# A change to a kernel

A Trainium2 kernel in raw Bass. Each change is traced through the code before it is run; then its result is given, and at the end why.

## The inputs

From the reference program:

~~~python
kernel_name = 'mk_perceiver_d1_seqx_r8_8704a6'
~~~

The reference program's inputs, by name, type and shape:

~~~text
x: float32 [1, 64, 256]
ctx_2048: float32 [1, 6272, 256]
L0_xattn_Wq: float32 [256, 256]
L0_xattn_Wk: float32 [256, 256]
L0_xattn_Wv: float32 [256, 256]
L0_attn_wq_codes: float32 [256, 2048]
L0_attn_wq_scales: float32 [8, 2048]
L0_attn_bq: float32 [2048]
L0_attn_wk_codes: float32 [256, 2048]
L0_attn_wk_scales: float32 [8, 2048]
L0_attn_bk: float32 [2048]
L0_attn_wv_codes: float32 [256, 2048]
L0_attn_wv_scales: float32 [8, 2048]
L0_attn_bv: float32 [2048]
L0_attn_wo_codes: float32 [2048, 256]
L0_attn_wo_scales: float32 [64, 256]
L0_attn_bo: float32 [256]
L0_ffn_gate_w: float32 [8, 256]
L0_ffn_gate_bias: float32 [8]
L0_ffn_shared_gw: float32 [704, 256]
L0_ffn_shared_dw: float32 [256, 352]
L0_ffn_up_w: float32 [8, 352, 256]
L0_ffn_down_w: float32 [8, 256, 176]
~~~

## The kernel

This version passes the check below. Parts that the changes do not touch are left out, as marked.

~~~python
from contextlib import ExitStack
import concourse.bass as bass
from concourse import mybir
F32 = mybir.dt.float32
F32R = mybir.dt.float32r
F16 = mybir.dt.float16
U32 = mybir.dt.uint32
ACT = mybir.ActivationFunctionType
ALU = mybir.AluOpType
AX_X = mybir.AxisListType.X
P = 128
N = 64
D = 256
DC = D // P
M = 6272
T = M // P
XH, XD = 32, 8
PAIRS = XH // 2
TERMS = 3
ROWS = TERMS * XD
RT = P // 4
KC = XH * RT // P
RG = P // RT
VW = 2 * XD + 1
CT = 32
CG = P // CT
HALF = N * XH // 2
SH, SD = 16, 128
HJ = SH // 2
HB = HJ // 2
FEAT = SH * SD
QB = 32
WS = 1024
RING = 4
NSL = DC * FEAT // WS
NB = D // QB
NQKV = 3 * NSL
UNITS = 4 * NSL
EARLY, LATE = 3, 14
# ... lines 40 to 54 stand in the diff
    def __init__(self, i, c):
        self.i, self.c = i, c
    def ahead(self, k):
        return Tile(self.i, self.c + k)
    def exists(self):
        return self.i is not None or 0 <= self.c < T
    def slot(self, n):
        return self.c % n
    def count(self, per=1, plus=0):
        at = per * self.c + plus
# ... lines 65 to 78 stand in the diff
    for c in range(LOOP1, LAST + 1):
        body(Tile(None, c))
def wait(engine, semaphore, count):
    if count is not None:
        engine.wait_ge(semaphore, count)
def perceiver(nc, x, ctx_t, xwq, xwkv, codes, scales, wo_scales, qkv_bias, bo, gate_w, gate_bias,
              up_w, down_w, eye, expert_ids, out):
    with ExitStack() as stack:
        def sb(name, shape, dt=F32):
            return stack.enter_context(nc.sbuf_tensor(name, shape, dt))
# ... lines 89 to 91 left out
        def ready(name):
            if name not in once:
                once[name] = sem(name)
            return once[name]
# ... lines 96 to 99 left out
        eps_rms = sb("eps_rms", [P, 1])
        x_sb = sb("x_sb", [N, D])
        wq_sb = sb("wq_sb", [P, DC, D])
        wkv_f = sb("wkv_f", [P, DC, 2 * D])
        wkv_hi = sb("wkv_hi", [P, DC, 2 * D], F32R)
        wkv_lo = sb("wkv_lo", [P, DC, 2 * D], F32R)
        w_all = sb("w_all", [P, 4 * NSL, WS])
        s_ring = sb("s_ring", [P, RING, WS // DC])
        bias_t = sb("bias_t", [SD, 3, SH])
        bo_sb = sb("bo_sb", [N, D])
# ... lines 110 to 132 stand in the diff
        mv = sb("mv", [N, 2])
        rs = sb("rs", [N, 4])
        q_f = sb("q_f", [N, D])
        q_sq = sb("q_sq", [N, D])
        q_ss = sb("q_ss", [N, 3, XH])
        q_n = sb("q_n", [N, D])
        q_room = sb("q_room", [N, XH, RT], F16)
        o_sb = sb("o_sb", [P, CG * P])
        o_den = sb("o_den", [N, 2, PAIRS])
        o_cat = sb("o_cat", [N, PAIRS, 2, XD])
        x1 = sb("x1", [N, D])
        x1b, x2 = q_f, q_sq
        qk_sb = room[:, 0:FEAT].rearrange("p (w s n) -> p w s n", w=2, s=2)
        v_tok = room[:, FEAT:FEAT + 1024]
        pT = room[:, 3072:3584].rearrange("p (i m) -> p i m", m=P)
# ... lines 148 to 160 left out
        g_m1 = sb("g_m1", [P, E])
        g_m = sb("g_m", [P, E])
        g_w = sb("g_w", [P, E])
        g_sum = sb("g_sum", [P, 2])
        g_we = sb("g_we", [P, E // 2])
# ... lines 166 to 172 stand in the diff
        ps_qkT = [[ps[:, 6, :], ps[:, 0, :]], [ps[:, 7, :], ps[:, 1, :]]]
        ps_v = [ps[:, 4, :], ps[:, 5, :]]
        ps_s = [ps[:, 2 + s, 0:2 * P] for s in range(2)]
        ps_pT = [ps[:, 6 + s, 0:2 * P] for s in range(2)]
        ps_oTh = [[ps[:, 2 * s + b, 0:HB * N].rearrange("p (j n) -> p j n", n=N) for b in range(2)] for s in range(2)]
        ps_wo, ps_down = ps[:, 7, 0:D], ps[:, 6, 0:D]
        ctx_in = [sem(f"ctx_in{k}") for k in range(4)]
        ctx_hi_done, ctx_lo_done = sem("ctx_hi_done"), sem("ctx_lo_done")
        kv_mm, sq_done, ss_done = sem("kv_mm"), sem("sq_done"), sem("ss_done")
        ln_done, r_done, kn_done = sem("ln_done"), sem("r_done"), sem("kn_done")
        k1_done, k2_done, v_done = sem("k1_done"), sem("k2_done"), sem("v_done")
        keys_in = [sem(f"keys_in{k}") for k in range(4)]
        scores_mm, exp_done, pv_done = sem("scores_mm"), sem("exp_done"), sem("pv_done")
        unit_in = [sem(f"unit_in{u}") for u in range(UNITS)]
        unit_done = sem("unit_done")
        qk_mm, v_mm, q_out, k_out, v_out = sem("qk_mm"), sem("v_mm"), sem("q_out"), sem("k_out"), sem("v_out")
# ... lines 189 to 197 left out
        def key_part(tile, a):
            return key_parts(tile)[:, :, a, :]
        block = stack.enter_context(nc.Block())
        @block.sync
        def _(sp):
            sp.dma_start(x_sb[:], x).then_inc(ready("x_in"), 16)
            sp.dma_start(wkv_f[:, 1], xwkv[:, 1]).then_inc(ready("wkv_in1"), 16)
            def load(t):
                if t >= 4:
                    sp.wait_ge(ctx_hi_done, t - 3)
                    sp.wait_ge(ctx_lo_done, t - 3)
                sp.dma_start(ctx_f[:, t % 4], ctx_t[t]).then_inc(ctx_in[t % 4], 16)
            def turn(t):
                sp.wait_ge(k2_done, t + 1)
                if t >= 4:
                    sp.wait_ge(scores_mm, t - 3)
                rows = k12[:, t % 4].rearrange("p h w -> p (h w)")
                sp.dma_start_transpose(kT[:, t % 4], rows).then_inc(keys_in[t % 4], 16)
            def load_codes(u, half):
                cols = slice(half * 512, (half + 1) * 512)
                sp.dma_start(w_all[:, u, cols], codes[:, u, cols]).then_inc(unit_in[u], 16)
            def load_scales(u):
                if u < NQKV:
                    if u >= RING:
                        sp.wait_ge(unit_done, u - RING + 1)
                    sp.dma_start(s_ring[:, u % RING], scales[u].unsqueeze(0).to_broadcast(
                        [P // NB, NB, 512])).then_inc(unit_in[u], 16)
                else:
                    k = DC * (u % 2)
                    sp.wait_ge(unit_done, u - 1 if u >= LATE else NQKV - RING + k + DC)
# ... lines 228 to 241 stand in the diff
                if EARLY <= u < LATE and piece == 2:
                    load_scales(u)
# ... lines 244 to 271 stand in the diff
        @block.gpsimd
        def _(pool):
            pool.memset(zeros[:], 0.0).then_inc(ready("zeros"), 1)
            pool.memset(q_room[:, :, ROWS:RT], 0.0).then_inc(ready("pads"), 1)
            pool.memset(k12[:, :, :, ROWS:RT], 0.0).then_inc(ready("pads"), 1)
            pool.memset(v_sb[:, :, :, VW - 1], 1.0).then_inc(ready("v_ones"), 1)
            pool.wait_ge(ready("eye_in"), 16)
            nc.gpsimd.tensor_copy(ident16[:], ident[:]).then_inc(ready("ident16"), 1)
            def dequantise(u, piece):
                if piece == 0:
                    pool.wait_ge(unit_in[u], 3 * 16)
                w = w_all[:, u].rearrange("p (c n) -> p c n", c=DC)
                if u < NQKV:
                    scale = s_ring[:, u % RING].unsqueeze(1).to_broadcast([P, DC, WS // DC])
                else:
                    scale = s_ring[:, DC * (u % 2):DC * (u % 2) + DC]
                lo, hi = THIRDS[piece]
# ... lines 289 to 308 stand in the diff
            for u in range(LATE, UNITS):
                for piece in range(len(THIRDS)):
                    dequantise(u, piece)
        def layernorm_act(act, name):
            act.wait_ge(ready(name + "_stats"), 2)
            nc.scalar.activation(rs[:, 0:1], mv[:, 1:2], ACT.Ln, bias=eps_ln[0:N]).then_inc(ready(name + "_ln"), 1)
            act.wait_ge(ready(name + "_ln"), 1)
            nc.scalar.activation(rs[:, 1:2], rs[:, 0:1], ACT.Exp, scale=-0.5).then_inc(ready(name + "_r"), 1)
        @block.scalar
        def _(act):
# ... lines 319 to 321 left out
            act.dma_start(ctx_f[:, 0], ctx_t[0]).then_inc(ctx_in[0], 16)
            act.wait_ge(ready("eps_set"), 2)
            layernorm_act(act, "ln1")
            def rounded_weights(c):
                act.wait_ge(ready(f"wkv_in{c}"), 16)
                nc.scalar.activation(wkv_hi[:, c], wkv_f[:, c], ACT.Copy).then_inc(ready(f"wkv_hi{c}"), 1)
            rounded_weights(0)
            act.wait_ge(ctx_in[0], 16)
            nc.scalar.activation(ctx_hi[:, 0], ctx_f[:, 0], ACT.Copy).then_inc(ctx_hi_done, 1)
            rounded_weights(1)
            def queries_copied():
                act.wait_ge(ready("q_mm"), 1)
                nc.scalar.activation(q_f[:], ps[0:N, 0, 0:D], ACT.Copy).then_inc(ready("q_copied"), 1)
                act.wait_ge(ready("q_copied"), 1)
                nc.scalar.activation(q_sq[:], q_f[:], ACT.Square).then_inc(ready("q_sq"), 1)
            def queries_rms():
                act.wait_ge(ready("q_ss"), 1)
                nc.scalar.activation(q_ss[:, 1], q_ss[:, 0], ACT.Ln, bias=eps_rms[0:N],
# ... lines 340 to 373 stand in the diff
                nc.scalar.activation(qk_sb[:, 0, s], ps_qk[0][s], ACT.Copy).then_inc(q_out, 1)
                act.wait_ge(qk_mm, 2 * s + 2)
                nc.scalar.activation(qk_sb[:, 1, s], ps_qk[1][s], ACT.Copy).then_inc(k_out, 1)
            for s in range(2):
                pairs = slice(2 * s, 2 * s + 2)
                act.wait_ge(att_shifted, s + 1)
                nc.scalar.activation(s_p[:, pairs], s_p[:, pairs], ACT.Exp, scale=float(SD) ** -0.5).then_inc(att_exp, 1)
                act.wait_ge(v_mm, s + 1)
                nc.scalar.activation(v_tok[:, s * 512:(s + 1) * 512], ps_v[s], ACT.Copy).then_inc(v_out, 1)
                act.wait_ge(pT_mm, s + 1)
                nc.scalar.activation(pT[:, pairs], ps_pT[s].rearrange("p (i m) -> p i m", m=P),
                                     ACT.Copy).then_inc(pT_out, 1)
            layernorm_act(act, "ln3")
            act.wait_ge(ready("gate_mm"), 1)
            nc.scalar.activation(g_sc[:], ps[:, 6, 0:E], ACT.Sigmoid).then_inc(ready("gate_scores"), 1)
            def hidden_out(r):
                act.wait_ge(hT_mm, r + 1)
                nc.scalar.activation(heT[:, r], ps[0:HC, r, 0:2 * P].rearrange("p (s m) -> p s m", s=2),
                                     ACT.Copy).then_inc(hT_out, 1)
            for r in range(NR):
                act.wait_ge(up_mm, r + 1)
                nc.scalar.activation(sig[:, r], ps[:, r, 0:H], ACT.Sigmoid).then_inc(sig_done, 1)
# ... lines 396 to 399 left out
        def layernorm_dve(dve, name, src):
# ... lines 401 to 409 left out
            nc.vector.tensor_scalar(rs[:, 3:4], rs[:, 2:3], rs[:, 1:2], rs[:, 1:2], ALU.mult,
                                    ALU.mult).then_inc(newton, 1)
            dve.wait_ge(newton, 2)
            nc.vector.tensor_scalar(rs[:, 2:3], rs[:, 3:4], -0.5, 1.5, ALU.mult, ALU.add).then_inc(newton, 1)
            dve.wait_ge(newton, 3)
            nc.vector.tensor_scalar(rs[:, 3:4], rs[:, 2:3], rs[:, 1:2], None, ALU.mult).then_inc(newton, 1)
            dve.wait_ge(newton, 4)
            nc.vector.tensor_scalar(h_sb[:].rearrange("p (c r b) -> p b c r", c=DC, b=NB),
                                    src.rearrange("p (b c r) -> p b c r", b=NB, c=DC), mv[:, 0:1], rs[:, 3:4],
                                    ALU.subtract, ALU.mult).then_inc(ready(name + "_h"), 1)
        @block.vector
        def _(dve):
            nc.vector.memset(eps_ln[:], LN_EPS).then_inc(ready("eps_set"), 1)
# ... lines 423 to 435 stand in the diff
                nc.vector.tensor_reduce(q_ss[:, 0], q_sq[:].rearrange("p (h d) -> p h d", d=XD), AX_X,
                                        ALU.add).then_inc(ready("q_ss"), 1)
            def queries_split():
                dve.wait_ge(ready("q_r"), 1)
                nc.vector.scalar_tensor_tensor(
                    qn, q_f[:].rearrange("p (h d) -> p h d", d=XD), float(XD) ** -0.5,
                    q_ss[:, 2].unsqueeze(2).to_broadcast([N, XH, XD]), ALU.mult, ALU.mult).then_inc(
                    ready("q_n"), 1)
                dve.wait_ge(ready("q_n"), 1)
                for a in (0, 2):
                    nc.vector.tensor_copy(q_parts[:, :, a, :], qn).then_inc(ready("q_parts"), 1)
                dve.wait_ge(ready("q_parts"), 2)
                nc.vector.tensor_tensor(q_parts[:, :, 1, :], qn, q_parts[:, :, 0, :],
                                        ALU.subtract).then_inc(ready("q_parts"), 1)
            def queries_placed():
# ... lines 451 to 510 stand in the diff
            dve.wait_ge(ready("o_den"), 1)
            for h in range(2):
                nc.vector.tensor_tensor(
                    o_cat[:, :, h, :].rearrange("p (c f) d -> p f c d", f=2),
                    ps_oT[:, h, :, h * XD:(h + 1) * XD].rearrange("p (f c) d -> p f c d", f=2),
                    o_den[:, h].rearrange("p (f c) -> p f c", f=2).unsqueeze(3).to_broadcast([N, 2, KC, XD]),
                    ALU.mult).then_inc(ready("o_cat"), 1)
# ... lines 518 to 525 left out
            nc.vector.tensor_copy(hT[:], ps[:, 5, 0:DC * N].rearrange("p (c n) -> p c n", c=DC)).then_inc(
# ... lines 527 to 534 left out
            def shifted(s):
# ... lines 536 to 540 left out
                nc.vector.tensor_tensor(s_p[:, pairs], sc, s_max[:, pairs].unsqueeze(3).to_broadcast([P, 2, 2, N]),
                                        ALU.subtract).then_inc(att_shifted, 1)
# ... lines 543 to 614 left out
        def _(pe):
            def transpose_h(name):
                pe.wait_ge(ready(name + "_h"), 1)
                for c in range(DC):
                    last = nc.tensor.transpose(ps[:, 5, c * N:(c + 1) * N], h_sb[:, c * P:(c + 1) * P],
                                               ident[0:N, 0:N])
                last.then_inc(ready(name + "_hT_mm"), 1)
            def keep_busy(n, bank=3):
                for _ in range(n):
                    nc.tensor.matmul(ps[:, bank, :], zeros[:, 0:P], zeros[:], start=True, stop=True, skip_group_check=True)
            def contract(dst, rhs, **flags):
                for c in range(DC):
                    last = nc.tensor.matmul(dst, hT[:, c, :], rhs(c), start=(c == 0), stop=(c == DC - 1))
# ... lines 628 to 633 left out
            def queries_mm():
                pe.wait_ge(ready("wq_in"), 16)
                pe.wait_ge(ready("ln1_hT"), 1)
                contract(ps[0:N, 0, 0:D], lambda c: wq_sb[:, c, :]).then_inc(ready("q_mm"), 1)
            def queries_turned():
                pe.wait_ge(ready("q_parts"), 3)
                pe.wait_ge(ready("ident16"), 1)
                pe.wait_ge(ready("pads"), 2)
                flat = q_room[:].rearrange("p r w -> p (r w)")
                for c in range(KC):
                    last = nc.tensor.transpose(ps[:, 1, :].bitcast(F16)[:, c * N:(c + 1) * N],
                                               flat[:, c * P:(c + 1) * P], ident16[0:N, 0:N])
                last.then_inc(ready("qT_mm"), 1)
            def scores(t):
                if t.i is None and t.c == 0:
# ... lines 649 to 697 stand in the diff
                    at = g * P + h * N
                    last = nc.tensor.transpose(ps[0:N, h, g * P:(g + 1) * P], o_sb[:, at:at + N], ident[:])
            last.then_inc(ready("oT_cross"), 1)
            keep_busy(16)
# ... lines 702 to 708 stand in the diff
                                                w_all[:, 3 * (2 * b + s) + w, c * 512:(c + 1) * 512],
                                                start=(c == 0), stop=(c == DC - 1), skip_group_check=True)
                return last
            def turn_heads(w, s, copied, done):
                pe.wait_ge(copied, s + 1)
                for j in range(HB):
                    last = nc.tensor.transpose(ps_qkT[w][s][:, j * P:(j + 1) * P],
                                               qk_sb[:, w, s, j * SD:(j + 1) * SD], ident[:])
                last.then_inc(done, 1)
            def attend(s):
                pe.wait_ge(biased, 2 * s + 2)
                for j in range(s * HB, (s + 1) * HB):
                    a, i = j % 2, j // 2 % 2
                    for b in range(2):
                        at = (2 * i + b) * N
                        last = nc.tensor.matmul(ps_s[s][a * N:(a + 1) * N, at:at + N], qkT[:, 0, j, b],
                                                qkT[:, 1, j, b], start=True, stop=True, skip_group_check=True)
                last.then_inc(att_mm, 1)
            def turn_probs(s):
                pe.wait_ge(att_p, s + 1)
                for i in range(2):
                    last = nc.tensor.transpose(ps_pT[s][:, i * P:(i + 1) * P],
                                               s_p[:, 2 * s + i].rearrange("p b k -> p (b k)"), ident[:])
                last.then_inc(pT_mm, 1)
            def weigh(s):
                pe.wait_ge(v_out, s + 1)
                pe.wait_ge(pT_out, s + 1)
                for j in range(s * HB, (s + 1) * HB):
                    a, i = j % 2, j // 2
                    for b in range(2):
                        last = nc.tensor.matmul(ps_oTh[s][b][:, j % HB], v_tok[b * N:(b + 1) * N, j * SD:(j + 1) * SD],
                                                pT[b * N:(b + 1) * N, i, a * N:(a + 1) * N], start=True, stop=True,
                                                skip_group_check=True)
                last.then_inc(oT_mm, 1)
            wo = w_all[:, NQKV:].rearrange("p s (h n) -> p (s h) n", n=D)
            def join_heads(s):
                pe.wait_ge(oT_out, 2 * s + 2)
                for j in range(s * HB, (s + 1) * HB):
                    for b in range(2):
# ... lines 748 to 767 stand in the diff
            pe.wait_ge(pT_out, 2)
            pe.wait_ge(unit_done, UNITS)
            join_heads(0)
            join_heads(1).then_inc(ready("wo_mm"), 1)
            keep_busy(13)
            transpose_h("ln3")
            pe.wait_ge(ready("ln3_hT"), 1)
            for a in range(2):
                for c in range(DC):
                    last = nc.tensor.matmul(ps[a * N:(a + 1) * N, 6, 0:E], hT[:, c, :], gate_sb[:, c, :],
                                            start=(c == 0), stop=(c == DC - 1), skip_group_check=True)
            last.then_inc(ready("gate_mm"), 1)
            pe.wait_ge(ready("up_in"), NR * 16)
            def go_up(r):
                for c in range(DC):
                    for a in range(2):
                        last = nc.tensor.matmul(ps[a * N:(a + 1) * N, r, 0:2 * H], hT[:, c, :], up_sb[:, c, r, a],
                                                start=(c == 0), stop=(c == DC - 1), skip_group_check=True)
                last.then_inc(up_mm, 1)
            def turn_hidden(r):
                pe.wait_ge(hid_done, r + 1)
                for s in range(2):
                    last = nc.tensor.transpose(ps[0:HC, r, s * P:(s + 1) * P], hid[:, r, s * HC:(s + 1) * HC], ident[:])
                last.then_inc(hT_mm, 1)
            def go_down(r):
                pe.wait_ge(hT_out, r + 1)
                for s in range(2):
                    for a in range(2):
                        last = nc.tensor.matmul(ps_down[a * N:(a + 1) * N], heT[:, r, s, a * N:(a + 1) * N],
# ... lines 797 to 869 left out
~~~

## The check

Each version is built for the chip and then run in the instruction-level simulator with its race detector on. The run must end, and the outputs must be finite and agree with the reference within bounds. A version can fail by a data race, a semaphore race, a deadlock, NaN or inf, wrong values, a read of memory that it has not written, or a refusal by the build. The simulator fills memory that was never written with NaN and refuses most reads of bytes that still belong to an earlier tile. The race detector takes semaphore waits and drains, with what follows from them, as order. Queue order serves between TensorE's matmuls and transposes, except in the row-tile case below; on another engine it does not order a compute instruction's write after an earlier compute instruction's read, whatever the distance. It also counts as data races, when nothing orders them, two engines on one PSUM bank and 32-partition quadrant, reads included; two matmuls from different row tiles of one tiling mode into one bank and quadrant; and two Pool instructions in which different Q7 cores both read or both write the same 16 partitions, the cores being counted from each operand's start partition. A wait on an engine's compute instruction covers its earlier compute instructions. Most reads of SBUF or PSUM bytes last written under another tensor's name are refused, padding included.

## Change 1, to the kernel above

~~~diff
--- before.py
+++ after.py
@@ -40,15 +40,16 @@
 E, TOPK, H, HS = 8, 2, 176, 352
 HC = H // 2
 NR = E // 2 + 1
-U = 8
-PROJ, KV, TR, PV = 5, 4, 3, -1
-FIRST, LAST = -(PROJ + 1), T - PV
-HEAD = KV
-LOOP0 = 1 - PV
-ITERS = (T - PROJ - 1 - LOOP0) // U
+U = 12
+SPLIT, PROJ, KEYS = 7, 5, 4
+FIRST, LAST = -1, T
+HEAD = 4
+LOOP0 = 3
+ITERS = (T - SPLIT - LOOP0) // U
 LOOP1 = LOOP0 + ITERS * U
-LAG = 7
-DEQ_AT = [3 * u + 3 * max(0, u - NQKV + 1) for u in range(LATE)]
+BANKS, VALUES, PROBS = 3, 12, 3
+LOADED = 10
+DEQ_AT = [2 + 3 * u + (1, 2)[u - NQKV] if u >= NQKV else 2 + 3 * u for u in range(LATE)]
 THIRDS = ((0, 172), (172, 344), (344, 512))
 LN_EPS, RMS_EPS = 1e-5, 1e-6
 class Tile:
@@ -65,14 +66,21 @@
         if self.i is None:
             return at if at > 0 else None
         return self.i * (U * per) + at
+    def is_odd(self):
+        return self.c % 2 == 1
+    def batch(self, plus=0):
+        if self.i is None and self.c < 2:
+            return self.c + 1 + plus if self.c + 1 + plus > 0 else None
+        at = self.c // 2 + 2 + plus
+        if self.i is None:
+            return at if at > 0 else None
+        return self.i * (U // 2) + at
     def landed(self):
         n = (self.c // 4 + 1) * 16
         return n if self.i is None else self.i * (16 * U // 4) + n
-def steps(engine, body, after):
+def steps(engine, body):
     for c in range(FIRST, LOOP0):
         body(Tile(None, c))
-        if c in after:
-            after[c]()
     with engine.Fori(0, ITERS) as i:
         for j in range(U):
             body(Tile(i, LOOP0 + j))
@@ -110,23 +118,23 @@
         gate_sb = sb("gate_sb", [P, DC, E])
         gb_sb = sb("gb_sb", [P, E])
         up_sb = sb("up_sb", [P, DC, NR, 2, 2 * H])
-        dn_sb = sb("dn_sb", [HC, NR, 2, 2, D])
         ctx_f = sb("ctx_f", [P, 4, DC, P])
         ctx_hi = sb("ctx_hi", [P, 2, DC, P], F32R)
         ctx_lo = sb("ctx_lo", [P, 2, DC, P], F32R)
         k_sq = sb("k_sq", [P, 2, D])
-        k_ss = sb("k_ss", [P, 2, XH])
-        k_ln = sb("k_ln", [P, 2, XH])
-        k_r = sb("k_r", [P, 2, XH])
+        k_ss = sb("k_ss", [P, 2, 2, XH])
+        k_ln = sb("k_ln", [P, 2, 2, XH])
+        k_r = sb("k_r", [P, 2, 2, XH])
         k_n = sb("k_n", [P, 2, D])
         k12 = sb("k12", [P, 4, XH, RT], F16)
-        v_flat = sb("v_flat", [P, 8 * PAIRS * VW])
-        v_sb = v_flat[:].rearrange("p (s r v) -> p s r v", s=8, r=PAIRS)
+        late = sb("late", [P, NR * 4 * D])
+        dn_sb = late[0:HC, :].rearrange("p (r a s d) -> p r a s d", r=NR, a=2, s=2)
+        v_sb = late[:, 0:VALUES * PAIRS * VW].rearrange("p (s r v) -> p s r v", s=VALUES, r=PAIRS)
         kT = sb("kT", [P, 4, KC, P], F16)
         qT = sb("qT", [P, KC, N], F16)
         zeros = sb("zeros", [P, 512], F16)
-        room = sb("room", [P, 4 * HALF])
-        probs = room[:, 0:4 * HALF].rearrange("p (s g n) -> p s g n", s=2, g=RG)
+        room = sb("room", [P, PROBS * 2 * HALF])
+        probs = room[:].rearrange("p (s g n) -> p s g n", s=PROBS, g=RG)
         h_sb = sb("h_sb", [N, D])
         hT = sb("hT", [P, DC, N])
         bn = sb("bn", [N, 6])
@@ -166,7 +174,7 @@
         sig, act_g, hid = (room[:, k * NR * H:(k + 1) * NR * H].rearrange("p (r n) -> p r n", n=H) for k in range(3))
         heT = room[0:HC, 3 * NR * H:3 * NR * H + 2 * NR * P].rearrange("p (r s m) -> p r s m", r=NR, s=2)
         ps = stack.enter_context(nc.psum_tensor("ps", [P, 8, 512], F32))
-        ps_kv = [ps[:, 4, :], ps[:, 5, :]]
+        ps_kv = [ps[:, 4, :], ps[:, 5, :], ps[:, 7, :]]
         ps_o = ps[:, 6, :]
         ps_oT = ps[0:N, 0:2, :].rearrange("p s (r v) -> p s r v", v=CT)
         ps_qk = [[ps[:, 0, :], ps[:, 2, :]], [ps[:, 1, :], ps[:, 3, :]]]
@@ -228,14 +236,12 @@
                     sp.dma_start(s_ring[:, k:k + DC].rearrange("p c n -> p (c n)"),
                                  wo_scales[u - NQKV].unsqueeze(0).to_broadcast(
                                      [QB, P // QB, WS])).then_inc(unit_in[u], 16)
-            def load_early(t):
-                u = t - (LAG - EARLY)
-                if u >= 0:
-                    for half in range(2):
-                        load_codes(u, half)
-                    load_scales(u)
-            def load_piece(t):
-                u, piece = divmod(t - LAG, 4)
+            def load_unit(u):
+                for half in range(2):
+                    load_codes(u, half)
+                load_scales(u)
+            def load_piece(p):
+                u, piece = divmod(p, 4)
                 u += EARLY
                 if EARLY <= u < LATE and piece < 2:
                     load_codes(u, piece)
@@ -244,28 +250,41 @@
                 if u < EARLY + len(small) and piece == 3:
                     dst, src = small[u - EARLY]
                     sp.dma_start(dst, src).then_inc(ready("small_in"), 16)
-            def load_round(r):
+            def load_up(r):
                 sp.dma_start(up_sb[:, :, r], up_w[:, :, r]).then_inc(ready("up_in"), 16)
+            def load_down(r):
                 sp.dma_start(dn_sb[:, r], down_w[:, r]).then_inc(ready("down_in"), 16)
             small = ((bias_t[:], qkv_bias), (bo_sb[:], bo.to_broadcast([N, D])), (gate_sb[:], gate_w),
                      (gb_sb[:], gate_bias.to_broadcast([P, E])), (iota[:], expert_ids))
             sp.dma_start(wq_sb[:], xwq).then_inc(ready("wq_in"), 16)
-            load(1)
-            for t in range(2, T + LAG):
-                if t >= LAG:
-                    turn(t - LAG)
-                if t < T:
-                    load(t)
-                if t < LAG:
-                    load_early(t)
-                else:
-                    load_piece(t)
+            for t in range(1, 5):
+                load(t)
+            load_unit(0)
+            load(5)
+            load(6)
+            turn(0)
+            load_unit(1)
+            load(7)
+            load(8)
+            turn(1)
+            load_unit(2)
+            turn(2)
+            turn(3)
+            for a in range(-1, T - PROJ, 2):
+                for k in range(2):
+                    if a + LOADED + k < T:
+                        load(a + LOADED + k)
+                    load_piece(a + 1 + k)
+                for k in range(2):
+                    if a + PROJ + k < T:
+                        turn(a + PROJ + k)
             for u in range(LATE, UNITS):
-                for half in range(2):
-                    load_codes(u, half)
-                load_scales(u)
+                load_unit(u)
             for r in range(NR):
-                load_round(r)
+                load_up(r)
+            sp.wait_ge(pv_done, T)
+            for r in range(NR):
+                load_down(r)
             sp.wait_ge(ready("y"), 1)
             sp.dma_start(out, x_sb[:]).then_inc(ready("out_written"), 16)
             sp.wait_ge(ready("out_written"), 16)
@@ -289,20 +308,32 @@
                 done = nc.gpsimd.tensor_tensor(w[:, :, lo:hi], w[:, :, lo:hi], scale[:, :, lo:hi], ALU.mult)
                 if piece == len(THIRDS) - 1:
                     done.then_inc(unit_done, 1)
+            def context_low(k):
+                t = Tile(None, k)
+                pool.wait_ge(ctx_hi_done, k + 1)
+                nc.gpsimd.tensor_tensor(ctx_lo[:, t.slot(2)], ctx_f[:, t.slot(4)],
+                                        ctx_hi[:, t.slot(2)].bitcast(F32), ALU.subtract).then_inc(ctx_lo_done, 1)
+            def keys_low(k):
+                t = Tile(None, k)
+                pool.wait_ge(k1_done, k + 1)
+                nc.gpsimd.tensor_tensor(key_part(t, 2), k_n[:, t.slot(2)].rearrange("p (h d) -> p h d", d=XD),
+                                        key_part(t, 0), ALU.subtract).then_inc(k2_done, 1)
+            context_low(0)
+            context_low(1)
+            context_low(2)
+            keys_low(0)
+            context_low(3)
+            context_low(4)
+            keys_low(1)
+            context_low(5)
+            keys_low(2)
+            keys_low(3)
             for c in range(FIRST, LAST + 1):
-                t = Tile(None, c)
-                split, keys = t.ahead(PROJ + 1), t.ahead(TR)
-                if split.exists():
-                    wait(pool, ctx_hi_done, split.count(plus=1))
-                    nc.gpsimd.tensor_tensor(ctx_lo[:, split.slot(2)], ctx_f[:, split.slot(4)],
-                                            ctx_hi[:, split.slot(2)].bitcast(F32),
-                                            ALU.subtract).then_inc(ctx_lo_done, 1)
-                if keys.exists():
-                    wait(pool, k1_done, keys.count(plus=1))
-                    nc.gpsimd.tensor_tensor(
-                        key_part(keys, 2),
-                        k_n[:, keys.slot(2)].rearrange("p (h d) -> p h d", d=XD),
-                        key_part(keys, 0), ALU.subtract).then_inc(k2_done, 1)
+                for k in range(2):
+                    if c % 2 == 1 and c + SPLIT + k < T:
+                        context_low(c + SPLIT + k)
+                    if c % 2 == 0 and c + KEYS + k < T:
+                        keys_low(c + KEYS + k)
                 for u, first in enumerate(DEQ_AT):
                     if first <= c < first + len(THIRDS):
                         dequantise(u, c - first)
@@ -340,34 +371,59 @@
                                      scale=1.0 / XD).then_inc(ready("q_ln"), 1)
                 act.wait_ge(ready("q_ln"), 1)
                 nc.scalar.activation(q_ss[:, 2], q_ss[:, 1], ACT.Exp, scale=-0.5).then_inc(ready("q_r"), 1)
-            def exps(t, half):
+            def squares(r):
+                wait(act, kv_mm, r.count(plus=1))
+                wait(act, ss_done, r.count(plus=-1))
+                nc.scalar.activation(k_sq[:, r.slot(2)], ps_kv[r.slot(BANKS)][:, 0:D], ACT.Square).then_inc(sq_done, 1)
+            def values_first(r):
+                nc.scalar.activation(
+                    v_sb[:, r.slot(VALUES), :, 0:2 * XD],
+                    ps_kv[r.slot(BANKS)][:, D:2 * D].rearrange("p (r v) -> p r v", v=2 * XD),
+                    ACT.Copy).then_inc(v_done, 1)
+            def keys_rms(r, first, last):
+                a = r.slot(4) // 2
+                wait(act, ss_done, r.count(plus=1))
+                nc.scalar.activation(k_ln[:, a, first:last + 1], k_ss[:, a, first:last + 1], ACT.Ln, bias=eps_rms[:],
+                                     scale=1.0 / XD).then_inc(ln_done, 1)
+                wait(act, ln_done, r.batch())
+                wait(act, kn_done, r.count(plus=-3 - last))
+                nc.scalar.activation(k_r[:, a, first:last + 1], k_ln[:, a, first:last + 1], ACT.Exp,
+                                     scale=-0.5).then_inc(r_done, 1)
+            def exps(t):
                 wait(act, scores_mm, t.count(plus=1))
-                wait(act, pv_done, t.count(2, half - 3))
-                banks = slice(2 * half, 2 * half + 2)
-                nc.scalar.activation(probs[:, t.slot(2), banks].rearrange("p g n -> p (g n)"),
-                                     ps[:, banks, :].rearrange("p g n -> p (g n)"), ACT.Exp).then_inc(exp_done, 1)
+                wait(act, pv_done, t.count(plus=1 - PROBS))
+                nc.scalar.activation(probs[:, t.slot(PROBS)].rearrange("p g n -> p (g n)"),
+                                     ps[:, 0:RG, :].rearrange("p g n -> p (g n)"), ACT.Exp).then_inc(exp_done, 1)
+            first = [Tile(None, k) for k in range(HEAD)]
+            squares(first[0])
+            keys_rms(first[0], 0, 0)
+            queries_copied()
+            values_first(first[0])
+            squares(first[1])
+            queries_rms()
+            keys_rms(first[1], 1, 1)
+            values_first(first[1])
+            squares(first[2])
+            values_first(first[2])
+            squares(first[3])
+            values_first(first[3])
+            keys_rms(first[3], 0, 1)
             def step(t):
-                if t.exists():
-                    exps(t, 0)
-                r = t.ahead(KV)
-                if r.exists():
-                    a = r.slot(2)
-                    wait(act, kv_mm, r.count(plus=1))
-                    wait(act, ss_done, r.count(plus=-1))
-                    nc.scalar.activation(k_sq[:, a], ps_kv[a][:, 0:D], ACT.Square).then_inc(sq_done, 1)
-                if r.i is None and 0 <= r.c < HEAD:
-                    nc.scalar.activation(v_sb[:, r.slot(8), :, 0:2 * XD], ps_kv[r.slot(2)][:, D:2 * D].rearrange("p (r v) -> p r v", v=2 * XD),
-                                         ACT.Copy).then_inc(v_done, 1)
-                if t.exists():
-                    exps(t, 1)
-                if r.exists():
-                    wait(act, ss_done, r.count(plus=1))
-                    nc.scalar.activation(k_ln[:, a], k_ss[:, a], ACT.Ln, bias=eps_rms[:],
-                                         scale=1.0 / XD).then_inc(ln_done, 1)
-                    wait(act, ln_done, r.count(plus=1))
-                    wait(act, kn_done, r.count(plus=-1))
-                    nc.scalar.activation(k_r[:, a], k_ln[:, a], ACT.Exp, scale=-0.5).then_inc(r_done, 1)
-            steps(act, step, {-4: queries_copied, -3: queries_rms})
+                if t.i is None and t.c == FIRST:
+                    exps(t.ahead(1))
+                elif t.exists() and not (t.i is None and t.c == 0):
+                    exps(t)
+                if t.is_odd():
+                    for r in (t.ahead(PROJ), t.ahead(PROJ + 1)):
+                        if r.exists():
+                            squares(r)
+                else:
+                    r = t.ahead(KEYS)
+                    if r.ahead(1).exists():
+                        keys_rms(r.ahead(1), 0, 1)
+                    elif r.exists():
+                        keys_rms(r, 0, 0)
+            steps(act, step)
             layernorm_act(act, "ln2")
             for s in range(2):
                 act.wait_ge(qk_mm, 2 * s + 1)
@@ -423,13 +479,15 @@
             nc.vector.memset(eps_rms[:], RMS_EPS).then_inc(ready("eps_set"), 1)
             dve.wait_ge(ready("x_in"), 16)
             layernorm_dve(dve, "ln1", x_sb[:])
-            for c in range(DC):
+            def weights_low(c):
                 dve.wait_ge(ready(f"wkv_hi{c}"), 1)
                 nc.vector.tensor_tensor(wkv_lo[:, c], wkv_f[:, c], wkv_hi[:, c].bitcast(F32), ALU.subtract).then_inc(
                     ready(f"wkv_lo{c}"), 1)
+            weights_low(0)
             dve.wait_ge(ready("ln1_hT_mm"), 1)
             nc.vector.tensor_copy(hT[:], ps[:, 5, 0:DC * N].rearrange("p (c n) -> p c n", c=DC)).then_inc(
                 ready("ln1_hT"), 1)
+            weights_low(1)
             qn = q_n[:].rearrange("p (h d) -> p h d", d=XD)
             def queries_squared():
                 dve.wait_ge(ready("q_sq"), 1)
@@ -451,60 +509,72 @@
                 dve.wait_ge(ready("qT_mm"), 1)
                 nc.vector.tensor_copy(qT[:], ps[:, 1, :].bitcast(F16)[:, 0:KC * N].rearrange(
                     "p (c n) -> p c n", c=KC)).then_inc(ready("qT"), 1)
-            def split_context(t):
-                split = t.ahead(PROJ + 1)
-                if split.i is None and split.c == 0:
-                    return
-                if split.exists():
-                    a = split.slot(4)
-                    n = (split.c // 4 + 1) * 16
-                    dve.wait_ge(ctx_in[a], n if split.i is None else split.i * (16 * U // 4) + n)
-                    if split.i is None and split.c == 1:
-                        dve.wait_ge(ctx_hi_done, 1)
-                    wait(dve, kv_mm, split.count(plus=-1))
-                    nc.vector.tensor_copy(ctx_hi[:, split.slot(2)], ctx_f[:, a]).then_inc(ctx_hi_done, 1)
+            def split_context(split):
+                a = split.slot(4)
+                dve.wait_ge(ctx_in[a], split.landed())
+                if split.i is None and split.c == 1:
+                    dve.wait_ge(ctx_hi_done, 1)
+                wait(dve, kv_mm, split.count(plus=-1))
+                nc.vector.tensor_copy(ctx_hi[:, split.slot(2)], ctx_f[:, a]).then_inc(ctx_hi_done, 1)
             def keys_summed(r):
                 wait(dve, sq_done, r.count(plus=1))
-                wait(dve, ln_done, r.count(plus=-1))
-                nc.vector.tensor_reduce(k_ss[:, r.slot(2)], k_sq[:, r.slot(2)].rearrange(
+                wait(dve, ln_done, r.batch(-2))
+                nc.vector.tensor_reduce(k_ss[:, r.slot(4) // 2, r.slot(2)], k_sq[:, r.slot(2)].rearrange(
                     "p (h d) -> p h d", d=XD), AX_X, ALU.add).then_inc(ss_done, 1)
             def values_copied(r):
                 wait(dve, kv_mm, r.count(plus=1))
-                wait(dve, pv_done, r.count(2, -10))
+                wait(dve, pv_done, r.count(plus=-SPLIT))
                 if r.i is None and r.c == HEAD:
                     dve.wait_ge(v_done, HEAD)
                 nc.vector.tensor_copy(
-                    v_sb[:, r.slot(8), :, 0:2 * XD],
-                    ps_kv[r.slot(2)][:, D:2 * D].rearrange("p (r v) -> p r v", v=2 * XD)).then_inc(v_done, 1)
+                    v_sb[:, r.slot(VALUES), :, 0:2 * XD],
+                    ps_kv[r.slot(BANKS)][:, D:2 * D].rearrange("p (r v) -> p r v", v=2 * XD)).then_inc(v_done, 1)
             def keys_scaled(r):
                 kn = k_n[:, r.slot(2)].rearrange("p (h d) -> p h d", d=XD)
-                wait(dve, r_done, r.count(plus=1))
+                wait(dve, r_done, r.batch())
                 wait(dve, k2_done, r.count(plus=-1))
                 nc.vector.tensor_tensor(
-                    kn, ps_kv[r.slot(2)][:, 0:D].rearrange("p (h d) -> p h d", d=XD),
-                    k_r[:, r.slot(2)].unsqueeze(2).to_broadcast([P, XH, XD]), ALU.mult).then_inc(kn_done, 1)
+                    kn, ps_kv[r.slot(BANKS)][:, 0:D].rearrange("p (h d) -> p h d", d=XD),
+                    k_r[:, r.slot(4) // 2, r.slot(2)].unsqueeze(2).to_broadcast([P, XH, XD]),
+                    ALU.mult).then_inc(kn_done, 1)
                 wait(dve, kn_done, r.count(plus=1))
                 back = r.ahead(-4)
                 if back.exists():
                     dve.wait_ge(keys_in[back.slot(4)], back.landed())
                 nc.vector.tensor_copy(key_parts(r)[:, :, 0:2, :], kn.unsqueeze(2).to_broadcast(
                     [P, XH, 2, XD])).then_inc(k1_done, 1)
+            first = [Tile(None, k) for k in range(HEAD + 2)]
+            split_context(first[1])
+            keys_summed(first[0])
+            split_context(first[2])
+            keys_scaled(first[0])
+            queries_squared()
+            split_context(first[3])
+            keys_summed(first[1])
+            queries_split()
+            keys_scaled(first[1])
+            split_context(first[4])
+            keys_summed(first[2])
+            queries_placed()
+            split_context(first[5])
+            keys_summed(first[3])
+            keys_scaled(first[2])
+            keys_scaled(first[3])
             def step(t):
-                r = t.ahead(KV)
-                if r.i is None and r.c < HEAD:
-                    if r.exists():
-                        keys_summed(r)
-                    split_context(t)
-                    if r.exists():
-                        keys_scaled(r)
+                if t.is_odd():
+                    for r in (t.ahead(PROJ), t.ahead(PROJ + 1)):
+                        if r.exists():
+                            values_copied(r)
+                            keys_summed(r)
+                    for split in (t.ahead(SPLIT), t.ahead(SPLIT + 1)):
+                        if split.exists():
+                            split_context(split)
                 else:
-                    split_context(t)
-                    if r.exists():
-                        keys_summed(r)
-                        values_copied(r)
-                        keys_scaled(r)
-            steps(dve, step, {-4: queries_squared, -3: queries_split, -2: queries_placed})
-            dve.wait_ge(pv_done, 2 * T)
+                    for r in (t.ahead(KEYS), t.ahead(KEYS + 1)):
+                        if r.exists():
+                            keys_scaled(r)
+            steps(dve, step)
+            dve.wait_ge(pv_done, T)
             nc.vector.tensor_copy(o_sb[:], ps_o).then_inc(ready("o_sb"), 1)
             dve.wait_ge(ready("oT_cross"), 1)
             nc.vector.reciprocal(o_den[:], ps_oT[:, :, :, VW - 1]).then_inc(ready("o_den"), 1)
@@ -649,49 +719,81 @@
                     pe.wait_ge(ready("qT"), 1)
                     pe.wait_ge(ready("v_ones"), 1)
                 pe.wait_ge(keys_in[t.slot(4)], t.landed())
-                wait(pe, exp_done, t.count(2))
+                wait(pe, exp_done, t.count())
                 for c in range(KC):
                     for g in range(RG):
                         rows = slice(g * RT, g * RT + ROWS)
                         last = nc.tensor.matmul(ps[:, g, c * N:(c + 1) * N], kT[rows, t.slot(4), c], qT[rows, c],
                                                 start=(c == 0), stop=(c == KC - 1), skip_group_check=True)
                 last.then_inc(scores_mm, 1)
-            def values(t, half):
-                wait(pe, exp_done, t.count(2, half + 1))
-                if half == 0:
-                    wait(pe, v_done, t.count(plus=1))
-                for c in range(KC):
-                    j, g = c % CG, 2 * half + c // CG
-                    last = nc.tensor.matmul(ps_o[CT * j:CT * j + VW, g * P:(g + 1) * P], v_sb[:, t.slot(8), 2 * c + half],
-                                            probs[:, t.slot(2), 2 * half:2 * half + 2, c * N:(c + 1) * N], start=False,
-                                            stop=False, skip_group_check=True)
+            def values(t):
+                wait(pe, exp_done, t.count(plus=1))
+                wait(pe, v_done, t.count(plus=1))
+                for half in range(2):
+                    for c in range(KC):
+                        j, g = c % CG, 2 * half + c // CG
+                        last = nc.tensor.matmul(ps_o[CT * j:CT * j + VW, g * P:(g + 1) * P],
+                                                v_sb[:, t.slot(VALUES), 2 * c + half],
+                                                probs[:, t.slot(PROBS), 2 * half:2 * half + 2, c * N:(c + 1) * N],
+                                                start=False, stop=False, skip_group_check=True)
                 last.then_inc(pv_done, 1)
+            def project(kv):
+                a = kv.slot(2)
+                bank = ps_kv[kv.slot(BANKS)]
+                wait(pe, v_done, kv.count(plus=1 - BANKS))
+                wait(pe, kn_done, kv.count(plus=1 - BANKS))
+                wait(pe, ctx_hi_done, kv.count(plus=1))
+                for c in range(DC):
+                    nc.tensor.matmul(bank, ctx_hi[:, a, c], wkv_hi[:, c], start=(c == 0), stop=False)
+                    nc.tensor.matmul(bank, ctx_hi[:, a, c], wkv_lo[:, c], start=False, stop=False)
+                wait(pe, ctx_lo_done, kv.count(plus=1))
+                for c in range(DC):
+                    last = nc.tensor.matmul(bank, ctx_lo[:, a, c], wkv_hi[:, c], start=False, stop=(c == DC - 1))
+                last.then_inc(kv_mm, 1)
+            def project_first():
+                pe.wait_ge(ctx_hi_done, 1)
+                for c in range(DC):
+                    pe.wait_ge(ready(f"wkv_hi{c}"), 1)
+                    nc.tensor.matmul(ps_kv[0], ctx_hi[:, 0, c], wkv_hi[:, c], start=(c == 0), stop=False)
+                pe.wait_ge(ctx_lo_done, 1)
+                for c in range(DC):
+                    nc.tensor.matmul(ps_kv[0], ctx_lo[:, 0, c], wkv_hi[:, c], start=False, stop=False)
+                for c in range(DC):
+                    pe.wait_ge(ready(f"wkv_lo{c}"), 1)
+                    last = nc.tensor.matmul(ps_kv[0], ctx_hi[:, 0, c], wkv_lo[:, c], start=False, stop=(c == DC - 1))
+                last.then_inc(kv_mm, 1)
+            project_first()
+            queries_mm()
+            project(Tile(None, 1))
+            project(Tile(None, 2))
+            queries_turned()
+            project(Tile(None, 3))
+            def drained(n):
+                pe.wait_ge(kn_done, T - 2)
+                pe.wait_ge(v_done, T - 2)
+                keep_busy(n, 5)
             def step(t):
-                pv, kv = t.ahead(PV), t.ahead(PROJ)
-                if t.exists():
+                ending = t.i is None and t.c > T - PROJ
+                if t.i is None and t.c == FIRST:
+                    scores(t.ahead(1))
+                elif t.exists() and not (t.i is None and t.c == 0):
                     scores(t)
-                for half in range(2):
-                    if pv.exists():
-                        values(pv, half)
-                if t.i is None and t.c >= T - PROJ:
-                    keep_busy(4, 7)
-                if kv.exists():
-                    wait(pe, ctx_hi_done, kv.count(plus=1))
-                    wait(pe, v_done, kv.count(plus=-1))
-                    wait(pe, kn_done, kv.count(plus=-1))
-                    a = kv.slot(2)
-                    for c in range(DC):
-                        if kv.i is None and kv.c == 0:
-                            pe.wait_ge(ready(f"wkv_hi{c}"), 1)
-                        nc.tensor.matmul(ps_kv[a], ctx_hi[:, a, c], wkv_hi[:, c], start=(c == 0), stop=False)
-                        if kv.i is None and kv.c == 0:
-                            pe.wait_ge(ready(f"wkv_lo{c}"), 1)
-                        nc.tensor.matmul(ps_kv[a], ctx_hi[:, a, c], wkv_lo[:, c], start=False, stop=False)
-                    wait(pe, ctx_lo_done, kv.count(plus=1))
-                    for c in range(DC):
-                        last = nc.tensor.matmul(ps_kv[a], ctx_lo[:, a, c], wkv_hi[:, c], start=False, stop=(c == DC - 1))
-                    last.then_inc(kv_mm, 1)
-            steps(pe, step, {-5: queries_mm, -2: queries_turned})
+                if ending:
+                    if t.c == T - PROJ + 2:
+                        values(t.ahead(-2))
+                    if t.c > T - PROJ + 1:
+                        values(t.ahead(-1))
+                    if t.c < T:
+                        drained(4)
+                elif t.is_odd():
+                    for kv in (t.ahead(PROJ), t.ahead(PROJ + 1)):
+                        if kv.exists():
+                            project(kv)
+                else:
+                    for pv in (t.ahead(-2), t.ahead(-1)):
+                        if pv.exists():
+                            values(pv)
+            steps(pe, step)
             pe.wait_ge(ready("o_sb"), 1)
             for h in range(2):
                 for g in range(CG):
@@ -702,7 +804,7 @@
             transpose_h("ln2")
             pe.wait_ge(ready("ln2_hT"), 1)
             pe.wait_ge(unit_done, NQKV)
-            def project(dst, w, s):
+            def project_heads(dst, w, s):
                 for c in range(DC):
                     for b in range(2):
                         last = nc.tensor.matmul(dst[b * N:(b + 1) * N], hT[:, c, :],
@@ -748,20 +850,20 @@
                         last = nc.tensor.matmul(ps_wo[b * N:(b + 1) * N], oT[:, b, j], wo[:, b * HJ + j],
                                                 start=(j == 0), stop=(j == HJ - 1), skip_group_check=True)
                 return last
-            project(ps_qk[0][0], 0, 0).then_inc(qk_mm, 1)
-            project(ps_qk[1][0], 1, 0).then_inc(qk_mm, 1)
+            project_heads(ps_qk[0][0], 0, 0).then_inc(qk_mm, 1)
+            project_heads(ps_qk[1][0], 1, 0).then_inc(qk_mm, 1)
             turn_heads(0, 0, q_out, att_qT)
-            project(ps_qk[0][1], 0, 1).then_inc(qk_mm, 1)
+            project_heads(ps_qk[0][1], 0, 1).then_inc(qk_mm, 1)
             turn_heads(1, 0, k_out, att_kT)
-            project(ps_qk[1][1], 1, 1).then_inc(qk_mm, 1)
+            project_heads(ps_qk[1][1], 1, 1).then_inc(qk_mm, 1)
             pe.wait_ge(q_out, 2)
             attend(0)
             turn_heads(0, 1, q_out, att_qT)
             turn_heads(1, 1, k_out, att_kT)
-            project(ps_v[0], 2, 0).then_inc(v_mm, 1)
+            project_heads(ps_v[0], 2, 0).then_inc(v_mm, 1)
             attend(1)
             turn_probs(0)
-            project(ps_v[1], 2, 1).then_inc(v_mm, 1)
+            project_heads(ps_v[1], 2, 1).then_inc(v_mm, 1)
             weigh(0)
             turn_probs(1)
             weigh(1)
~~~

### Trace

1. The diff, hunk by hunk.
 - Constants: U=12, SPLIT/PROJ/KEYS=7/5/4, FIRST=-1, LAST=49, HEAD=4, LOOP0=3, BANKS=3, VALUES=12, PROBS=3. `steps` loses `after`; `batch` and `is_odd` are new.
 - Buffers: k_ss/k_ln/k_r become [P,2,2,XH]; `late` holds both dn_sb and v_sb (12 slots); room grows to three probs slots.
 - PSUM: ps_kv gains bank 7 and rotates over 4, 5, 7.
 - SP: explicit prologue, loads and turns by pairs, `load_down` after pv_done.
 - Pool: `context_low` and `keys_low`, with prologue and pairs.
 - Act: squares, values_first, keys_rms by batch, one exps per tile.
 - DVE: prologue by hand; odd steps run values_copied, keys_summed, split_context; even steps run keys_scaled.
 - PE: project_first, project, values for both halves, drained, and the rename project_heads.

2. Loop arithmetic. ITERS = (49-7-3)//12 = 3 and LOOP1 = 39, so the loop covers steps 3..38 and the tail 39..49. Slots 2, 3, 4 and 12 all divide 12, so `slot` keeps its meaning across trips. In the last trip the furthest tile is 24+14+8 = 46, below 49, so `exists` returning True is right. `batch` advances by 6 a trip and `landed` by 48. These close.

3. Space and views. room goes from 4096 to 6144 floats (+8192 bytes). v_flat (8*16*17*4 = 8704 bytes) is gone; `late` is 5120 floats, what dn_sb had, and 12*16*17 = 3264 fits. The three statistics tensors add 768 bytes. Net growth is 256 bytes; the total cannot be formed from the printed lines. heT ends at 3920 floats, inside room.

4. Does `load_down` overwrite v_sb too soon? `sp.wait_ge(pv_done, T)` precedes it, and `values` increments pv_done once per tile, 49 in all. The value writers come before those matmuls through v_done. Both views carry the name `late`. Closed.

5. Can the prologue deadlock? DVE split(3) waits kv_mm>=2, which PE meets after `queries_mm`, whose inputs are ln1_hT and wq_in. Act's `queries_copied` needs q_mm only. `queries_split` waits q_r; Act reaches `queries_rms` after squares(1), which needs kv_mm 2. project(3) waits v_done>=1, kn_done>=1 and ctx_lo_done>=4; Pool runs keys_low(0) before context_low(3), and k1_done 1 comes from DVE keys_scaled(0), already passed. SP load(7) needs ctx_lo_done 4, after turn(0). At step -1, project(4) needs v_done and kn_done 2, and project(5) needs 3, all from the prologue. No cycle appears here.

6. k_r reuse: `wait(act, kn_done, r.count(plus=-3 - last))`. For r=5, last=1 the count is 1, yet tile 1 also reads k_r[:,0], so 2 would be expected. Is that a race? Before this, `wait(act, ss_done, r.count(plus=1))` waits for keys_summed(5), which follows keys_scaled(1) on DVE; a wait covers earlier instructions of the engine. In a middle trip keys_summed(t+5) of step t-1 likewise follows keys_scaled(t+1) of step t-4. Covered, despite the short count.

7. ctx_lo slot reuse: context_low(2) rewrites slot 0 read by project_first. It waits ctx_hi_done>=3, and split(2) itself waited kv_mm>=1. Covered.

8. The PSUM banks of ps_kv, prologue. Act runs `squares(first[0])`, `keys_rms(first[0], 0, 0)`, `queries_copied()`, `values_first(first[0])`. DVE's keys_scaled(0) waits r_done>=1, which keys_rms(0) gives, and reads bank 4 columns 0..255. values_first(0) reads bank 4 columns 256..511 and has no wait of its own. What orders the two? queries_copied waits q_mm, which PE produces from ln1_hT and wq_in, neither dependent on keys_scaled(0). The kn_done wait in keys_rms(0) has count -3, hence None. In the other direction, keys_scaled(0) waits for the Exp, which precedes values_first(0) on Act. Nothing orders them. Two engines read one bank over all quadrants. The removed code put the value copy before `k_ln`, so r_done covered it; the new order loses that edge. The Trainium skill, on PSUM, counts ScalarE read against VectorE read of one bank and quadrant as a collision, disjoint columns included.

9. Same question for tile 1: `keys_rms(first[1], 1, 1)` precedes `values_first(first[1])`, while keys_scaled(1) reads bank 5 after r_done 2. The pair is unordered as well. Tiles 2 and 3 are safe, because values_first(2) and (3) come before keys_rms(3).

10. The steady steps. The new odd step on DVE is `values_copied(r)` and then `keys_summed(r)`. values_copied waits kv_mm>=r+1 and pv_done>=r-7, then reads bank r%3. Act's squares(r) waits kv_mm>=r+1 and ss_done>=r-1, then reads the same bank. For r=4 (step -1, bank 5) DVE waits kv_mm 5 and v_done 4; Act waits kv_mm 5 and ss_done 3. Does ss_done 3 order it? That is keys_summed(2), long before. Does sq_done? Only keys_summed(4), behind values_copied(4), waits for it. So both reads are released by the same project(4). exps(0) delays Act but gives no edge. The removed code ran keys_summed first, and its sq_done wait ordered the square's read before the value copy.

11. Middle and last trips: r=20 gives kv_mm 21 on both sides, with ss_done 19 and pv_done 13; r=48 gives kv_mm 49 with ss_done 47 and pv_done 41. Neither orders the pair, so the conflict recurs for tiles 4 to 48.

12. Remaining places. scores(0) writes banks 0 to 3 after qT, whose chain includes q_copied, so Act's bank 0 read is over. probs slot reuse waits pv_done>=t-2 for three slots, which is exact. v_sb slot reuse at r waits pv_done>=r-7, stricter than the r-11 needed. `drained` writes bank 5 after kn_done>=47 and v_done>=47; bank 5 is c%3==1, last tile 46, so its readers are done.

13. Weighing. Deadlock, build limits and stale data found no support. Two unordered pairs of Act and DVE reads on a ps_kv bank remain: values_first(0) against keys_scaled(0) in the prologue, and values_copied(r) against squares(r) for every tile from 4 on. The missing edge is the same on any schedule, and the check counts reads on one bank. The forecast is a data race, a PSUM bank conflict, met on bank 4 first or else at tile 4.

Verdict before the run: it fails with a data race (chance of passing: 6 in 100).

### Result

The version failed with a data race.

~~~text
PsumBankConflict: PSUM bank conflict (core 0): Activation READ(ps) and the earlier DVE READ(ps) both use PSUM bank 4, partitions 0-31, and nothing orders them: the earlier instruction is DVE instruction #16 and engine Activation is only synchronized with DVE instructions through #14.
Prior Instruction I-1071 : DVE TensorTensor wait:S[r_done]>=1 out=[dt.float32@k_n_set:[[512, 128], [1, 256]]] in=[dt.float32@ps_set+2048:[[4096, 128], [1, 256]], dt.float32@k_r_set:[[128, 128], [1, 32], [0, 8]]] op=AluOpType.mult  update:S[kn_done]++1
Current Instruction I-710 : ACT Activation out=[dt.float32@late_set:[[5120, 128], [17, 16], [1, 16]]] in=[dt.float32@ps_set+2304:[[4096, 128], [1, 256]], 0, 1, 0] func=ActivationFunctionType.Copy  update:S[v_done]++1
~~~

## Trying a fix

Step 8 found this: I-710 is `values_first(first[0])`, I-1071 `keys_scaled(first[0])`, both reading bank 4 with no edge. Steps 9 to 11 name the same slip for tile 1 and the steady pairs. Value reads must precede `r_done` on Activation, or follow the `sq_done` wait on DVE.

~~~diff
--- before.py
+++ after.py
@@ -397,11 +397,11 @@
             first = [Tile(None, k) for k in range(HEAD)]
             squares(first[0])
+            values_first(first[0])
             keys_rms(first[0], 0, 0)
             queries_copied()
-            values_first(first[0])
             squares(first[1])
             queries_rms()
+            values_first(first[1])
             keys_rms(first[1], 1, 1)
-            values_first(first[1])
             squares(first[2])
             values_first(first[2])
@@ -565,6 +565,6 @@
                     for r in (t.ahead(PROJ), t.ahead(PROJ + 1)):
                         if r.exists():
+                            keys_summed(r)
                             values_copied(r)
-                            keys_summed(r)
                     for split in (t.ahead(SPLIT), t.ahead(SPLIT + 1)):
                         if split.exists():
~~~

`r_done` now covers the value reads of tiles 0 and 1, and the `sq_done` wait in `keys_summed(r)` puts each `squares(r)` read before `values_copied(r)`. No count changes. The moved value reads add no wait, and `squares(r)` needs only `ss_done` of tile r-2, so no cycle arises. A fault hidden behind the first message, or total space, remains the main risk. Chance of passing: 88 in 100.

The patched version passed the check.

The pass confirms that the two hunks, three moves in all, together close the conflict; no hunk was tested alone, and the patched version was not run on a chip. The patch cures the fault with real order. It gives up the overlap of the value copies with `keys_scaled` and `squares`. "must precede" is too strong: in the order before the patch, a wait for the tile's own `kn_done` before `values_first` of tiles 0 and 1 would also serve those two tiles. Before `values_first` of tile 2 or 3 such a wait would deadlock, because the `keys_rms(first[3], 0, 1)` that releases their `keys_scaled` comes later on Activation. "needs only `ss_done`" is false: `squares(r)` also waits for `kv_mm`. Total space was no risk: the failing version had already been built and run, and the patch allocates nothing.

## Why change 1 failed

The rule that decides comes from the message: ScalarE and VectorE reads of one bank and quadrant that nothing orders are a bank conflict, even at disjoint columns; by the Trainium skill's PSUM page such reads collide when they overlap in time. In the passing kernel the value copy preceded the `k_ln` activation, and DVE summed before copying. That page measured the error and mostly wrong data, so a chip run in which the reads overlap is harmed; not run.

The trace in hindsight. The forecast was right. Step 8 decided it.

Step 2 is false in "24+14+8 = 46": `split_context` runs only on odd steps, so the furthest tile is 24+13+8 = 45; its conclusion stands. Step 13 is false in "Two unordered pairs": step 9's tile 1 pair makes three groups. Step 11 is false in counting r=48 among the "last trips": tile 48 is handled at step 43, in the tail; its counts hold.

The first result settles step 8 only. Steps 9 to 11 named further faults; the code supports them, but no run shows them alone. The patched version has none: `values_first(first[1])` precedes `keys_rms(first[1], 1, 1)`, and `keys_summed(r)` waits for `sq_done` before `values_copied(r)`.

To carry over. When a reschedule moves one engine's PSUM access past an increment, or ahead of a wait, that ordered it against another engine's access to the same bank and quadrant, check that waits still order the two, even where both are reads and their columns are disjoint.
